# A change to a kernel

A Trainium2 kernel in raw Bass. Each change is traced through the code before it is run; then its result is given, and at the end why.

## The reference

~~~python
import numpy as np
import jax
import jax.numpy as jnp
def _softmax(x, axis=-1):
    return jax.nn.softmax(x, axis=axis)
def _gelu(x):
    return jax.nn.gelu(x, approximate=True)
def _silu(x):
    return jax.nn.silu(x)
def _sigmoid(x):
    return jax.nn.sigmoid(x)
def _layernorm(x, axis=-1, eps=1e-05):
    m = jnp.mean(x, axis=axis, keepdims=True)
    v = jnp.var(x, axis=axis, keepdims=True)
    return (x - m) / jnp.sqrt(v + eps)
def _scatter_add(tgt, idx, src, axis=0):
    return tgt.at[idx].add(src)
def _segment_sum(src, seg, n):
    return jax.ops.segment_sum(src, seg, n)
kernel_name = 'mk_macaron_d1_jaxref_r4_37a46c'
def setup_inputs(seed: int=0):
    np.random.seed(seed)
    _w = jnp.asarray
    def _L0_attn_setup():
        import jax, jax.numpy as jnp
        import numpy as np
        H = 16
        def _split_heads(t):
            B, N, D = t.shape
            return t.reshape(B, N, H, D // H).transpose(0, 2, 1, 3)
        key = jax.random.key(seed)
        ks = jax.random.split(key, 9)
        B, N, D = (4, 1024, 256)
        mk = lambda k, shape: jax.random.normal(k, shape, dtype=jnp.float32) * 0.02
        return {'x': jax.random.normal(ks[0], (B, N, D), dtype=jnp.float32), 'Wq': mk(ks[1], (D, D)), 'bq': mk(ks[2], (D,)), 'Wk': mk(ks[3], (D, D)), 'bk': mk(ks[4], (D,)), 'Wv': mk(ks[5], (D, D)), 'bv': mk(ks[6], (D,)), 'Wo': mk(ks[7], (D, D)), 'bo': mk(ks[8], (D,))}
    _L0_attn_in = _L0_attn_setup()
    def _L0_ffn_setup():
        import jax, jax.numpy as jnp
        import numpy as np
        E = 8
        K = 2
        CF = 1.25
        key = jax.random.key(seed)
        kx, kr, kg, ku, kd = jax.random.split(key, 5)
        D, F = (256, 1024)
        x = jax.random.normal(kx, (4, 512, D), dtype=jnp.float32)
        router_w = 0.02 * jax.random.normal(kr, (E, D), dtype=jnp.float32)
        wg = jax.random.normal(kg, (E, D, F), dtype=jnp.float32) / np.sqrt(D)
        wu = jax.random.normal(ku, (E, D, F), dtype=jnp.float32) / np.sqrt(D)
        wd = jax.random.normal(kd, (E, F, D), dtype=jnp.float32) / np.sqrt(F)
        return {'x': x, 'router_w': router_w, 'wg': wg, 'wu': wu, 'wd': wd}
    _L0_ffn_in = _L0_ffn_setup()
    _d = {'L0_attn_x': _L0_attn_in['x'], 'L0_attn_Wq': _L0_attn_in['Wq'], 'L0_attn_bq': _L0_attn_in['bq'], 'L0_attn_Wk': _L0_attn_in['Wk'], 'L0_attn_bk': _L0_attn_in['bk'], 'L0_attn_Wv': _L0_attn_in['Wv'], 'L0_attn_bv': _L0_attn_in['bv'], 'L0_attn_Wo': _L0_attn_in['Wo'], 'L0_attn_bo': _L0_attn_in['bo'], 'L0_ffn_router_w': _L0_ffn_in['router_w'], 'L0_ffn_wg': _L0_ffn_in['wg'], 'L0_ffn_wu': _L0_ffn_in['wu'], 'L0_ffn_wd': _L0_ffn_in['wd']}
    _x0 = _d['L0_attn_x']
    _d['L0_attn_x'] = jax.random.normal(jax.random.fold_in(jax.random.key(seed), 1), (4, 2048, 256), dtype=_x0.dtype)
    del _x0
    return _d
def reference(L0_attn_x, L0_attn_Wq, L0_attn_bq, L0_attn_Wk, L0_attn_bk, L0_attn_Wv, L0_attn_bv, L0_attn_Wo, L0_attn_bo, L0_ffn_router_w, L0_ffn_wg, L0_ffn_wu, L0_ffn_wd):
    def _L0_attn_ref(x, Wq, bq, Wk, bk, Wv, bv, Wo, bo):
        import jax, jax.numpy as jnp
        import numpy as np
        H = 16
        def _split_heads(t):
            B, N, D = t.shape
            return t.reshape(B, N, H, D // H).transpose(0, 2, 1, 3)
        B, N, D = x.shape
        d_head = D // H
        s = (d_head ** 0.5) ** (-0.25)
        q = _split_heads(x @ Wq + bq)
        _ = x @ Wk + bk
        v = _split_heads(x @ Wv + bv)
        q = jax.nn.softmax(q, axis=-1) * s
        k = jax.nn.softmax(q, axis=-2) * s
        ctx = jnp.einsum('bhnd,bhne->bhde', k, v)
        attn = jnp.einsum('bhnd,bhde->bhne', q, ctx)
        attn = attn.transpose(0, 2, 1, 3).reshape(B, N, D)
        return attn @ Wo + bo
    def _L0_ffn_ref(x, router_w, wg, wu, wd):
        import jax, jax.numpy as jnp
        import numpy as np
        E = 8
        K = 2
        CF = 1.25
        B, L, D = x.shape
        xf = x.reshape(-1, D)
        N = xf.shape[0]
        capacity = max(1, int(CF * N / E))
        logits = xf @ router_w.T
        probs = jax.nn.softmax(logits, axis=-1)
        topw, topi = jax.lax.top_k(probs, K)
        topw = topw / (topw.sum(-1, keepdims=True) + 1e-06)
        fe = topi.reshape(-1)
        fw = topw.reshape(-1)
        ft = jnp.repeat(jnp.arange(N), K)
        order = jnp.lexsort((-fw, fe))
        se, sw, st = (fe[order], fw[order], ft[order])
        counts = jax.ops.segment_sum(jnp.ones_like(se), se, num_segments=E)
        starts = jnp.cumsum(counts) - counts
        rank = jnp.arange(N * K) - starts[se]
        keep = rank < capacity
        pos = jnp.where(keep, rank, capacity)
        disp = jnp.zeros((E, capacity + 1, D), x.dtype).at[se, pos].set(xf[st])
        disp = disp[:, :capacity]
        g = jnp.einsum('ecd,edf->ecf', disp, wg)
        u = jnp.einsum('ecd,edf->ecf', disp, wu)
        eo = jnp.einsum('ecf,efd->ecd', jax.nn.silu(g) * u, wd)
        gathered = eo[se, jnp.minimum(pos, capacity - 1)]
        contrib = gathered * (sw * keep.astype(x.dtype))[:, None]
        out = jnp.zeros_like(xf).at[st].add(contrib)
        return out.reshape(B, L, D)
    x = L0_attn_x
    x = x + 0.5 * _L0_ffn_ref(_layernorm(x, axis=-1), L0_ffn_router_w, L0_ffn_wg, L0_ffn_wu, L0_ffn_wd)
    x = x + _L0_attn_ref(_layernorm(x, axis=-1), L0_attn_Wq, L0_attn_bq, L0_attn_Wk, L0_attn_bk, L0_attn_Wv, L0_attn_bv, L0_attn_Wo, L0_attn_bo)
    x = x + 0.5 * _L0_ffn_ref(_layernorm(x, axis=-1), L0_ffn_router_w, L0_ffn_wg, L0_ffn_wu, L0_ffn_wd)
    return x
_drawn_inputs = setup_inputs
def setup_inputs(seed=0):
    import zlib
    import numpy as np
    out = dict(_drawn_inputs(seed))
    spreads = {}
    factors = {'L0_attn_Wq': 26.057,
     'L0_attn_bq': 200.0,
     'L0_attn_Wv': 8.0,
     'L0_attn_bv': 5.917,
     'L0_attn_Wo': 6.276}
    for name, (base, spread) in spreads.items():
        noise = np.random.default_rng([zlib.crc32(name.encode()), seed]).standard_normal(out[name].shape)
        drawn = base * np.exp(spread * noise) if base else spread * noise
        out[name] = jnp.asarray(drawn.astype(out[name].dtype))
    for name, factor in factors.items():
        out[name] = (out[name] * factor).astype(out[name].dtype)
    return out
~~~

## The kernel

This version passes the check below. Parts that the changes do not touch are left out, as marked.

~~~python
import concourse.bass as bass
from concourse import mybir
from contextlib import ExitStack
from collections import namedtuple
def macaron_block(nc, x, wq, bq, wv, bv, wo, bo, router_w, wg, wu, wd, out):
    f32, f16, b16, i32, u32 = (mybir.dt.float32, mybir.dt.float16, mybir.dt.bfloat16,
                               mybir.dt.int32, mybir.dt.uint32)
    ALU, ACT, AX = mybir.AluOpType, mybir.ActivationFunctionType, mybir.AxisListType
    add, sub, mult = ALU.add, ALU.subtract, ALU.mult
    P = 128
    B, SEQ, D = x.shape
    N = B * SEQ
    E, _, F = wg.shape
    C = int(1.25 * N / E)
    NT = N // P
    KD = D // P
    FT = F // P
    H = 16
    DH = D // H
    HS = float((DH ** 0.5) ** -0.25)
    QTOP = 2.0 ** 14
    BT = SEQ // P
    QUADS = BT // 4
    ST = C // P
    CH = 4
    CW = C // CH
    HB = 4
    UNITS = FT * CH
    G4 = 4
    PAIR = 2 * G4
    STEPS = NT // PAIR
    TC = NT // G4
    LT = 8
    LP = NT // LT
    EPS = 1e-5
    XSCALE = 2.0 ** 10
    WTOP = 13
    LOOP_STEPS = 56
    HSHIFT = 2.0 ** -39
    ROUNDS = 15
    ONE = 1 << 23
    ROUND = 1.5 * 2.0 ** 23
    HALF = (P - 1) / 2
    xf = x.rearrange("b n d -> (b n) d")
    of = out.rearrange("b n d -> (b n) d")
    x_v = xf.rearrange("(t p) d -> p t d", p=P)
    o_v = of.rearrange("(t p) d -> p t d", p=P)
    ctx = ExitStack()
    with ctx:
        def sb(name, shape, dt):
            return ctx.enter_context(nc.sbuf_tensor(name, shape, dt))
        def sem(name):
            return ctx.enter_context(nc.semaphore(name))
        bank = [ctx.enter_context(nc.psum_tensor(f"bank{i}", [P, 512], f32)) for i in range(8)]
        RW = D + E
        rows_d = nc.dram_tensor("rows_d", [N, RW], f32, kind="Internal").ap()
        x1_d = nc.dram_tensor("x1_d", [N, D], f32, kind="Internal").ap()
        rows_v = rows_d[:, 0:D].rearrange("(t p) c -> p t c", p=P)
        weights_v = rows_d[:, D:RW].rearrange("(c g p) w -> p g c w", p=P, g=G4)
        x1_v = x1_d.rearrange("(t p) d -> p t d", p=P)
        xs = sb("xs", [P, NT, D], f32)
        flat = xs[:, :, :].rearrange("p t d -> p (t d)")
        hcols = FT * C
        hid = flat[:, 0:hcols].bitcast(f16).rearrange("p (a f c) -> p a f c", a=2, f=FT)
        stage = flat[:, hcols:hcols + ST * D].rearrange("p (s d) -> p s d", s=ST)
        rows = sb("rows", [P, 2, G4, 2 * D], f16)
        rows32 = rows[:, :, :, :].rearrange("p b t c -> p (b t c)").bitcast(f32).rearrange("p (b t c) -> p b t c", b=2, t=G4)
        xn = sb("xn", [P, 2, G4, D], f32)
        xt2 = sb("xt2", [P, 2, 2, 2 * KD, P], f16)
        bst = sb("bst", [P, 2, G4, 6], f32)
        mv = bank[1][:, 256:256 + 4 * G4].rearrange("p (r g s) -> p r g s", r=2, g=G4)
        mean_r = bank[1][:, 272:272 + 2 * G4].rearrange("p (r g) -> p r g", r=2)
        rstd = sb("rstd", [P, 2, G4], f32)
        nmean = sb("nmean", [P, 2, G4], f32)
        ident16 = sb("ident16", [P, P], f16)
        ident = sb("ident", [P, P], f32)
        sel8 = sb("sel8", [P, E], f32)
        same_e = sb("same_e", [P, P], f32)
        before_e = sb("before_e", [P, P], f32)
        edesc = sb("edesc", [P, E], f32)
        mhalf = sb("mhalf", [P, G4], f32)
        slot_a = sb("slot_a", [P, P, LT], b16)
        slot_b = sb("slot_b", [P, ST], f32)
        digit_f = sb("digit_f", [P, ROUNDS + 1], f32)
        cand_f = sb("cand_f", [P, ROUNDS + 1, 4], f32)
        cand_i = sb("cand_i", [P, ROUNDS + 1, 4], i32)
        rw8 = sb("rw8", [E, D], f32)
        rwa = sb("rwa", [P, 2], f32)
        rws = sb("rws", [P, 8], f32)
        rwh = sb("rwh", [E, 2, D], f16)
        rwT = sb("rwT", [P, 2, KD, E], f16)
        lg = sb("lg", [P, NT, E], f32)
        t1 = sb("t1", [P, NT, E], f32)
        t2 = sb("t2", [P, NT, E], f32)
        t3 = sb("t3", [P, NT, E], f32)
        v1 = sb("v1", [P, NT], f32)
        v2 = sb("v2", [P, NT], f32)
        wT = sb("wT", [P, 4 * P], f32)
        wS = sb("wS", [P, 4 * P], f32)
        kT = sb("kT", [P, 4 * P], f32)
        rT = sb("rT", [P, 4 * P], f32)
        cand = sb("cand", [P, 3, 4], i32)
        flags = sb("flags", [P, 3], f32)
        digit = sb("digit", [P, 1], f32)
        digit_at = sb("digit_at", [P, 1], i32)
        cnt = sb("cnt", [P, 3], f32)
        am4 = sb("am4", [P, 3, 4], f32)
        sc_all = sb("sc_all", [P, E, 6], f32)
        tot = sb("tot", [P, 4], f32)
        pos_a = sb("pos_a", [P, E, NT], b16)
        pos_b = sb("pos_b", [P, E, NT], b16)
        val = sb("val", [P, NT, 2], b16)
        pos_i = sb("pos_i", [P, NT], f32)
        hot_a = sb("hot_a", [P, 2, P, LT], b16)
        hot_b = sb("hot_b", [P, 2, LT, ST], b16)
        hot_v = sb("hot_v", [P, 2, LT, 2, ST], b16)
        id_next = sb("id_next", [P, ST], u32)
        id_cur = sb("id_cur", [P, ST], u32)
        w_next = sb("w_next", [P, ST], f32)
        w_tmp = sb("w_tmp", [P, ST], f32)
        w_fac = sb("w_fac", [P, ST], f32)
        v3 = sb("v3", [P, NT], f32)
        v4 = sb("v4", [P, NT], f32)
        raw_gu = sb("raw_gu", [P, 2, KD * F], f32)
        raw_d = sb("raw_d", [P, KD * F], f32)
        raw = [raw_gu[:, 0, :], raw_gu[:, 1, :], raw_d[:, :]]
        wgu = [sb(f"w16_{m}", [P, 2, KD, F], f16) for m in "gu"]
        wdn = sb("w16_d", [P, 2, FT, D], f16)
        am = sb("am", [P, 3], f32)
        am_top = sb("am_top", [3, 1], f32)
        sc_next = sb("sc_next", [P, 6], f32)
        sc_cur = sb("sc_cur", [P, 6], f32)
        gat_w = sb("gat", [P, ST, RW], f32)
        gat = gat_w[:, :, :].rearrange("p s c -> p (s c)").bitcast(f16).rearrange("p (s c) -> p s c", s=ST)
        xT = sb("xT", [P, 2 * KD, C], f16)
        unit_buf = sb("unit_buf", [P, G4 * 2 * D], f32)
        reached = xn[:, 0, 0:2, :].rearrange("p t d -> p (t d)")
        act_s = unit_buf[:, 0:2 * CW].rearrange("p (b c) -> p b c", b=2)
        h32 = unit_buf[:, 2 * CW:(2 + HB) * CW].rearrange("p (b c) -> p b c", b=HB)
        wq32 = sb("wq32", [P, KD, D], f32)
        wv32 = sb("wv32", [P, KD, D], f32)
        wo32 = sb("wo32", [P, KD, D], f32)
        wq16 = sb("wq16", [P, 2, KD, D], f16)
        bq32 = sb("bq32", [2, D], f32)
        bq_part = kT[0:2, KD * P:KD * P + D].bitcast(f16).rearrange("p (a d) -> p a d", a=2)
        bq16 = sb("bq16", [2, D], f16)
        bq_max = sb("bq_max", [2, 1], f32)
        bq_one = sb("bq_one", [2, P], f16)
        bo_b = sb("bo_b", [P, D], f32)
        bv_p = sb("bv_p", [P, KD], f32)
        same_h = sb("same_h", [P, P], f32)
# ... lines 152 to 181 left out
        def ffn_sems(p):
            names = ("loaded kept stat_ready rstd_ready xn_ready hi_ready lo_ready stored0 stored1 turned turned_ok cent_ready "
                     "logit_ready logit_out dstep ex_ready w_ready wt_turned counted compared ranked offset_ready "
                     "third_ready third_counted slots_ready back_turned hot_a_ready hot_b_ready hot_v_ready piece_used ids_ready "
# ... lines 186 to 193 left out
        class Chain:
            def __init__(self, eng, sm):
                self.eng, self.sm, self.base, self.n = eng, sm, 0, 0
            def mark(self, ins):
                self.n += 1
                return ins.then_inc(self.sm, 1)
            def wait(self):
                self.eng.wait_ge(self.sm, self.base + self.n)
            def step(self, ins):
                self.mark(ins)
                self.wait()
            def enter(self, i, per):
                self.start, self.per = self.base + self.n, per
                self.base, self.n = self.start + i * per, 0
            def leave(self, trips):
                assert self.n == self.per, (self.n, self.per)
                self.base, self.n = self.start + trips * self.per, 0
        gathered = [sem(f"gathered{j}") for j in range(ST // 2)]
        turned = [sem(f"rows_turned{j}") for j in range(ST // 2)]
# ... lines 213 to 215 left out
        at = namedtuple("AttentionSems", at_names)(*(sem(f"at_{n}") for n in at_names))
# ... lines 217 to 223 left out
        def scales(ch, v, a, s, inv):
            ch.step(v.tensor_scalar_max(s, a, 2.0 ** -20))
            ch.step(v.tensor_scalar(s.bitcast(i32), s.bitcast(i32), 0x7F800000, None, ALU.bitwise_and))
            ch.step(v.tensor_scalar(s.bitcast(i32), s.bitcast(i32), -1.0, float((254 + WTOP) * ONE), mult, add))
            ch.step(v.tensor_scalar(inv.bitcast(i32), s.bitcast(i32), -1.0, float(254 * ONE), mult, add))
# ... lines 229 to 244 left out
        def bc(ap, axis, n):
            ap = ap.unsqueeze(axis)
            shape = list(ap.shape)
            shape[axis] = n
            return ap.to_broadcast(shape)
        def col(ap, i, n=1):
            return ap[:, i:i + n] if isinstance(i, int) else ap[:, bass.ds(i, n)]
# ... lines 252 to 270 left out
        def route_part(ap, h):
            return ap[:, 0:PAIR * FIRST] if h == 0 else ap[:, PAIR * FIRST:NT]
        def in_batches(b):
            return not isinstance(b, int) or 0 <= b < B
        at_rows = [rows[:, 0], rows[:, 1]]
        spare_w = wgu[0][:, :, :, :].rearrange("p a k f -> p (a k f)").rearrange("p (b t c) -> p b t c", b=2, t=G4)
        at_rows += [spare_w[:, 0], spare_w[:, 1]]
        at_xt = [xt2[:, :, :, :, :].rearrange("p h t c n -> p (h t) c n"),
                 wgu[1][:, :, :, :].rearrange("p a k f -> p (a k f)")[:, 0:G4 * 2 * D].rearrange(
                     "p (t c n) -> p t c n", t=G4, c=2 * KD)]
        def turned_by(q):
            b, j = q
            return 16 * (QUADS // 2 * b + j // 2 + 1)
        xt2_flat = xt2[:, :, :, :, :].rearrange("p h t c n -> p h (t c n)")
        FIRST = STEPS - 2
        TURN_BANK = (0, 3)
        SPLIT_FROM = 2
        AMAX_TURN, AMAX_SPREAD = 0, 1
        AMAX_AT = {7 + 2 * k: (k // 4, k % 4) for k in range(12)}
        PIECE_AT = {6 + 2 * i: i for i in range(LP)}
        PE_PIECE_AT = {u + 3: i for u, i in PIECE_AT.items()}
        @block.gpsimd
        def _(pool):
            gs = Chain(pool, s_gstep)
            gs.mark(pool.memset(ident[:, :], 0.0))
            gs.step(pool.memset(ident16[:, :], 0.0))
            for m in (ident, ident16):
                gs.mark(pool.affine_select(out=m[:, :], in_=m[:, :], compare_op=ALU.not_equal, fill=1.0, base=0,
                                           pattern=[[-1, P]], channel_multiplier=1))
            for S in sems:
                for sm, n in ((S.stored0, 16), (S.stored1, 16), (S.turned_ok, 2), (S.lo_ready, 2), (S.logit_out, 1),
                              (S.s_ready, 2), (S.h32_ready, 2), (S.h_ready, HB), (S.d_out, 2), (S.d_ready, 1),
                              (S.piece_used, 2)):
                    pool.sem_inc(sm, n)
            pool.sem_inc(at.x2, 2)
            small = dict(allow_small_or_imprecise_dtypes=True)
            gs.mark(pool.iota(edesc[:, :], [[-1, E]], base=E, channel_multiplier=0, **small))
            gs.step(pool.memset(mhalf[:, :], -0.5))
            gs.mark(pool.iota(slot_a[:, :, :], [[1, P], [0, LT]], base=0, channel_multiplier=0, **small))
            gs.mark(pool.iota(slot_b[:, :], [[P, ST]], base=P, channel_multiplier=0, **small))
            gs.mark(pool.iota(val[:, :, 0], [[1, NT]], base=1, channel_multiplier=0, **small))
            gs.mark(pool.iota(val[:, :, 1], [[0, NT]], base=0, channel_multiplier=1, **small))
            for r in range(ROUNDS):
                gs.mark(pool.memset(digit_f[:, r:r + 1], 4.0 ** (ROUNDS - 1 - r)))
            gs.mark(pool.memset(digit_f[:, ROUNDS:], 0.0))
            gs.step(pool.iota(cand_f[:, :, :], [[0, ROUNDS + 1], [1, 4]], base=0, channel_multiplier=0, **small))
            gs.step(pool.tensor_tensor(cand_f[:, :, :], cand_f[:, :, :], bc(digit_f[:, :], 2, 4), mult))
            gs.mark(pool.tensor_copy(cand_i[:, :, :], cand_f[:, :, :]))
            pool.wait_ge(s_boot, 2)
            gs.step(pool.affine_select(out=before_e[:, :], in_=same_e[:, :], compare_op=ALU.is_gt, fill=0.0, base=0,
                                       pattern=[[1, P]], channel_multiplier=-1))
            pool.sem_inc(s_const, 1)
            def list_piece(S, n, i):
                r, at = i % 2, slice(i * LT, (i + 1) * LT)
                pool.wait_ge(S.hot_b_ready, LP * n + i + 1)
                pool.tensor_tensor(hot_v[:, r], bc(hot_b[:, r], 2, 2), bc(val[:, at, :], 3, ST), mult).then_inc(S.hot_v_ready, 1)
            def gather(S, n):
                pool.wait_ge(S.ids_ready, n + 1)
                settle(pool)
                for s in range(ST):
                    pool.indirect_dma_start(
                        out=gat_w[:, s, :], out_offset=None, in_=rows_d,
                        in_offset=bass.IndirectOffsetOnAxis(ap=id_next[:, s:s + 1], axis=0),
                        bounds_check=N - 1).then_inc(gathered[s // 2], 16)
            def expert(S, e, dst, last):
                if not last:
                    for i in range(LP):
                        list_piece(S, e + 1, i)
                    gather(S, e + 1)
                for s in range(ST):
                    pool.wait_ge(S.d_out, ST * e + s + 1 + 2)
                    settle(pool)
                    pool.indirect_dma_start(
                        out=dst, out_offset=bass.IndirectOffsetOnAxis(ap=id_cur[:, s:s + 1], axis=0),
                        in_=stage[:, s, :], in_offset=None, bounds_check=N - 1, compute_op=add).then_inc(S.added, 16)
                pool.wait_ge(S.added, 16 * ST * e + 16 * ST)
                pool.sem_inc(S.landed, 1)
            def ffn(S, dst, head, beside):
# ... lines 349 to 351 left out
                def low(q, r):
                    pool.wait_ge(S.hi_ready, q + 1)
                    pool.tensor_tensor(rows[:, r, :, D:2 * D], xn[:, r, :, :], rows[:, r, :, 0:D],
                                       sub).then_inc(S.lo_ready, 1)
                def step(i, beside):
                    power(2 * i + 1, 1)
                    low(2 * i, 0)
                    beside(2 * i)
                    power(2 * i + 2, 0)
                    low(2 * i + 1, 1)
                    beside(2 * i + 1)
# ... lines 363 to 385 left out
            def norm_low(b, j):
                pool.wait_ge(at.hi, QUADS * b + j + 1)
                pool.tensor_tensor(at_rows[j][:, :, D:2 * D], xn[:, j % 2, :, :], at_rows[j][:, :, 0:D],
                                   sub).then_inc(at.lo, 1)
            def queries_low(b, j):
                pool.wait_ge(at.qhi, QUADS * b + j + 1)
                pool.tensor_tensor(qrow[:, j % 2, :, D:2 * D], qb[:, j % 2], qrow[:, j % 2, :, 0:D],
                                   sub).then_inc(at.qlo, 1)
            def keys_low(b, j):
                pool.wait_ge(at.ekhi, QUADS * b + j + 1)
                pool.tensor_tensor(ekrow[:, j % 2, :, D:2 * D], ekb[:, j % 2], ekrow[:, j % 2, :, 0:D],
                                   sub).then_inc(at.eklo, 1)
# ... lines 398 to 411 left out
        def _(sp):
# ... lines 413 to 415 left out
            def pair(ap, i):
                return col(ap, i * PAIR, PAIR)
            def store_rows(S, i):
                for b in range(2):
                    sp.wait_ge(S.lo_ready, 2 * i + b + 1 + 2)
                    sp.dma_start(col(rows_v, i * PAIR + b * G4, G4), rows32[:, b]).then_inc((S.stored0, S.stored1)[b], 16)
            def load_x(loaded, src_v, i):
                sp.dma_start(pair(xs, i), pair(src_v, i)).then_inc(loaded, 16)
            def load_quad(loaded, src_v, q):
                sp.dma_start(col(xs, q * G4, G4), col(src_v, q * G4, G4)).then_inc(loaded, 16)
# ... lines 426 to 441 left out
            def load_raw(S, n):
                src = raw_src(n)
                sp.wait_ge(gathered[ST // 2 - 1], 32 * (n + S.first))
# ... lines 445 to 448 left out
            def turn_rows(S, n, units=None):
                for s in range(ST):
# ... lines 451 to 461 left out
            def experts(S):
                sp.wait_ge(S.w_ready, 2)
                for g in range(G4):
                    sp.dma_start(weights_v[:, g], wT[:, g * P:(g + 1) * P].rearrange(
# ... lines 466 to 482 left out
            def keep(q):
                sp.wait_ge(at.x2, 2 * q + 2 + 2)
                settle(sp)
                sp.dma_start(col(o_v, q * G4, G4), col(xs, q * G4, G4)).then_inc(sems[1].kept, 16)
# ... lines 487 to 527 left out
            last = (B - 1) * QUADS
            turn_q(B - 1, QUADS - 1)
            keep(last - 2)
            keep(last - 1)
            for i in range(3):
                store_rows(sems[1], i)
            keep(last)
            keep(last + 1)
            store_rows(sems[1], 3)
            keep(last + 2)
            store_rows(sems[1], 4)
            keep(last + 3)
# ... lines 540 to 545 left out
        def _(act):
# ... lines 547 to 549 left out
            def ffn_in(S, head, beside):
# ... lines 551 to 559 left out
                def logits_out(i):
                    act.wait_ge(S.logit_ready, 4 * i + 4)
                    act.activation(col(lg, PAIR * i, PAIR).rearrange("p t e -> p (t e)"), bank[2][:, 0:PAIR * E], ACT.Copy,
                                   scale=rws[:, 6:7]).then_inc(S.logit_out, 1)
                def step(i, beside):
                    high(i, 0)
                    turned(2 * i - 1)
                    logits_out(i - 1)
                    beside(2 * i)
                    high(i, 1)
                    turned(2 * i)
                    beside(2 * i + 1)
# ... lines 572 to 606 left out
            def expert(S, e, last):
                act.wait_ge(S.cur_ready, e + 1)
                for u in range(UNITS):
# ... lines 610 to 612 left out
                    if u in (1, 3):
                        if u == 1:
                            act.wait_ge(S.raw_d, 16 * e + 16)
                            act.wait_ge(S.d_ready, ST * e + 1)
                        split_hi(2, u // 2, S.d_hi)
                unit_hi(S, e, UNITS - 1)
                for s in range(ST):
                    act.wait_ge(S.d_ready, ST * e + s + 1 + 1)
# ... lines 621 to 626 left out
                    if not last and 0 <= k < 4:
# ... lines 628 to 649 left out
            def norm_x(b, j):
# ... lines 651 to 653 left out
                for g in range(G4):
                    last = act.activation(xn[:, r, g, :], tiles(xs, G4 * q + g, 1)[:, 0], ACT.Identity,
                                          scale=rstd[:, r, g:g + 1], bias=nmean[:, r, g:g + 1])
                last.then_inc(at.xn, 1)
# ... lines 658 to 712 left out
        def _(dve):
            bs = Chain(dve, s_boot)
            dve.wait_ge(s_gstep, 4)
            bs.step(dve.tensor_reduce(sel8[:, :], ident[:, :].rearrange("p (t e) -> p e t", e=E), AX.X, add))
            bs.step(dve.tensor_copy(same_e[:, :].rearrange("p (t e) -> p t e", e=E), bc(sel8[:, :], 1, TC)))
# ... lines 718 to 725 left out
            def router(n):
# ... lines 727 to 732 left out
                if n == 1:
                    dve.wait_ge(s_boota, 1)
                    bs.step(dve.scalar_tensor_tensor(rwh[:, 1, :], rw8[:, :], rws[0:E, 0:1], rwh[:, 0, :], mult, sub))
# ... lines 736 to 739 left out
            def attention_constants():
                dve.wait_ge(s_boota, 2)
                bs.mark(dve.scalar_tensor_tensor(wq16[:, 1, :, :], wq32[:, :, :], rws[:, 1:2], wq16[:, 0, :, :], mult, sub))
                bs.step(dve.scalar_tensor_tensor(bq_part[:, 1], bq32[:, :], rws[0:2, 1:2], bq_part[:, 0], mult, sub))
                bs.step(dve.tensor_scalar(bq_part[:, 1], bq_part[:, 1], ident[0:2, 1:2], None, mult))
                bs.mark(dve.scalar_tensor_tensor(bq16[:, :], bq_part[:, 0], ident[0:2, 0:1], bq_part[:, 1], mult, add))
                bs.mark(dve.memset(ones[:, :], 1.0))
                bs.mark(dve.memset(bq_one[:, :], XSCALE))
                bs.step(dve.tensor_reduce(sel_h[:, :], ident[:, :].rearrange("p (h d) -> p h d", d=DH), AX.X, add))
                bs.step(dve.tensor_copy(same_h[:, :].rearrange("p (h d) -> p h d", d=DH), bc(sel_h[:, :], 2, DH)))
# ... lines 750 to 759 left out
            def weight_scales(S, ch, n):
                kept = col(sc_all, n)[:, 0]
# ... lines 762 to 767 left out
            def split_lo(m, h, done):
                r, hi, lo = halves(m, h)
                dve.scalar_tensor_tensor(lo, r, sc_next[:, m:m + 1] if m < 2 else sc_cur[:, 2:3], hi,
                                         mult, sub).then_inc(done, 1)
            def ffn_in(S, ch, wait_x, head, beside):
# ... lines 773 to 777 left out
                def moments(r):
                    ch.wait()
# ... lines 780 to 782 left out
                def variance(r):
                    ch.wait()
                    dve.tensor_scalar(rstd[:, r, :], mv[:, r, :, 1], EPS, XSCALE ** -2, add, mult).then_inc(S.stat_ready, 1)
# ... lines 786 to 788 left out
                def norm(i, r, tile):
                    if tile == 0:
                        dve.wait_ge(S.lo_ready, 2 * i + r + 1)
                    ins = dve.scalar_tensor_tensor(xn[:, r, tile, :], tiles(xs, i * PAIR + r * G4 + tile, 1)[:, 0],
                                                   rstd[:, r, tile:tile + 1],
                                                   mean_r[:, r, tile:tile + 1].to_broadcast([P, D]), mult, sub)
# ... lines 795 to 806 left out
                def step(i, beside):
                    for r in range(2):
                        turn(i, r)
                        beside(4 * i + 2 * r + 1)
                        beside(4 * i + 2 * r + 2)
# ... lines 812 to 823 left out
                ch.wait()
                for tile in range(G4):
                    norm(STEPS - 1, 1, tile)
            def route(S, ch):
                def top_two(h):
                    lgs, mask, ex, rest = (route_part(t, h) for t in (lg, t2, t1, t3))
                    m1, m2, m3, m4 = (route_part(t, h) for t in (v1, v2, v3, v4))
                    ed = bc(edesc[:, :], 1, PAIR * (FIRST if h == 0 else STEPS - FIRST))
                    dve.wait_ge(S.logit_out, (FIRST if h == 0 else STEPS) + 1)
                    ch.step(dve.tensor_reduce(m1, lgs, AX.X, ALU.max))
                    dve.tensor_tensor(lgs, lgs, bc(m1, 2, E), sub).then_inc(S.cent_ready, 1)
                    dve.wait_ge(S.cent_ready, h + 1)
                    ch.step(dve.scalar_tensor_tensor(mask, lgs, 0.0, ed, ALU.is_equal, mult))
                    ch.step(dve.tensor_reduce(m2, mask, AX.X, ALU.max))
                    ch.step(dve.tensor_tensor(mask, mask, bc(m2, 2, E), ALU.is_equal))
                    dve.wait_ge(S.ex_ready, h + 1)
                    ch.mark(dve.scalar_tensor_tensor(rest, mask, -2.0, ex, mult, add))
                    ch.step(dve.tensor_reduce(m1, ex, AX.X, add))
# ... lines 842 to 844 left out
                    ch.mark(dve.tensor_tensor(second, rest, bc(m3, 2, E), ALU.is_equal))
                    ch.step(dve.scalar_tensor_tensor(m4, m3, 1.0, m1, add, mult))
                    ch.mark(dve.tensor_tensor(second, second, ed, mult))
                    ch.step(dve.tensor_scalar(m4, m4, 1e-6, None, add))
                    ch.mark(dve.tensor_reduce(m2, second, AX.X, ALU.max))
                    ch.step(dve.reciprocal(m4, m4))
                    ch.mark(dve.tensor_tensor(second, second, bc(m2, 2, E), ALU.is_equal))
                    ch.step(dve.tensor_tensor(m1, m1, m4, mult))
                    ch.mark(dve.tensor_tensor(mask, mask, second, add))
                    ch.step(dve.tensor_tensor(ex, ex, bc(m1, 2, E), mult))
# ... lines 855 to 868 left out
                def rounds(i):
                    for k in range(3):
# ... lines 871 to 873 left out
                        for j, o in enumerate((kT[:, :], rT[:, :])):
                            c = dve.tensor_scalar(o, wS[:, :], cand[:, k, j + 1:j + 2].bitcast(f32), None, ALU.is_ge, add,
# ... lines 876 to 882 left out
                        ch.step(dve.tensor_scalar(flags[:, :], bank[4][:, 0:3], float(C), None, ALU.is_ge, add,
                                                  accum_out=digit[:, :]))
                        ch.step(dve.tensor_scalar(digit_at[:, :], digit[:, :], col(digit_f, r), None, mult))
                        ch.step(dve.scalar_tensor_tensor(cand[:, (k + 1) % 3, :], col(cand_i, r + 1)[:, 0], digit_at[:, :],
                                                         cand[:, k, 0:1].to_broadcast([P, 4]), ALU.bitwise_or,
                                                         ALU.bitwise_or))
                trips = (ROUNDS // 3 - 1) // 2
                with dve.Fori(0, trips) as i:
                    ch.enter(i, 2 * (9 + 3 * (not S.scaled)))
                    rounds(2 * i)
                    rounds(2 * i + 1)
                    ch.leave(trips)
                if not S.scaled:
                    ch.wait()
                    dve.tensor_reduce(am[:, :], am4[:, :, :], AX.X, ALU.max).then_inc(S.amax_ready, 1)
                rounds(ROUNDS // 3 - 1)
                thr = cand[:, 0, 0:1].bitcast(f32)
                ch.mark(dve.tensor_scalar(kT[:, :], wS[:, :], thr, None, ALU.is_gt, add, accum_out=cnt[:, 0:1]))
                dve.tensor_scalar(rT[:, :], wS[:, :], thr, None, ALU.is_equal, add,
                                  accum_out=cnt[:, 1:2]).then_inc(S.ranked, 1)
                if not S.scaled:
                    weight_top(S, 0)
                dve.wait_ge(S.offset_ready, 1)
                ch.mark(dve.tensor_scalar(tot[:, 0:1], bank[4][:, 0:1], -1.0, float(C), mult, add))
                ch.step(dve.tensor_copy(tot[:, 1:2], bank[4][:, 1:2]))
                ch.step(dve.tensor_tensor_scan(wS[:, :], rT[:, :], rT[:, :], tot[:, 1:2], add, ALU.max))
                ch.step(dve.scalar_tensor_tensor(rT[:, :], wS[:, :], tot[:, 0:1], rT[:, :], ALU.is_le, mult))
                ch.step(dve.tensor_tensor(kT[:, :], kT[:, :], rT[:, :], add))
                dve.tensor_tensor_scan(wS[:, :], kT[:, :], kT[:, :], 0.0, add, ALU.max).then_inc(S.ranked, 1)
                dve.wait_ge(S.offset_ready, 2)
                ch.step(dve.tensor_scalar(tot[:, 2:3], bank[4][:, 2:3], HALF, None, add))
                dve.scalar_tensor_tensor(rT[:, :], wS[:, :], tot[:, 2:3], kT[:, :], add, mult).then_inc(S.slots_ready, 1)
                weight_scales(S, ch, 0)
                dve.wait_ge(S.back_turned, 1)
                positions(ch, 0, 1)
            def positions(ch, e, n):
                t, p = pos_i[:, :].unsqueeze(2) if n == 1 else t2[:, :, 0:n], pos_b[:, e:e + n, :].rearrange("p e t -> p t e")
                back = bank[5][:, :].rearrange("p (t e) -> p t e", e=E)[:, :, e:e + n]
                ch.step(dve.tensor_scalar(t, back, 1.0 / P, ROUND, mult, add))
                ch.step(dve.tensor_scalar(p, t, ROUND, float(P), sub, mult))
                ch.step(dve.scalar_tensor_tensor(pos_a[:, e:e + n, :].rearrange("p e t -> p t e"), back, HALF, p, add, sub))
            def list_piece(S, n, i):
                r, at = i % 2, slice(i * LT, (i + 1) * LT)
                pa, pb = (col(a[:, :, at], n)[:, 0] for a in (pos_a, pos_b))
                dve.wait_ge(S.piece_used, LP * n + i + 1)
                dve.tensor_tensor(hot_b[:, r], bc(slot_b[:, :], 1, LT), bc(pb, 2, ST),
                                  ALU.is_equal).then_inc(S.hot_b_ready, 1)
                dve.tensor_tensor(hot_a[:, r], bc(pa, 1, P), slot_a[:, :, :], ALU.is_equal).then_inc(S.hot_a_ready, 1)
                if isinstance(n, int) and n == 0:
                    dve.wait_ge(S.hot_b_ready, i + 1)
                    dve.tensor_tensor(hot_v[:, r], bc(hot_b[:, r], 2, 2), bc(val[:, at, :], 3, ST),
                                      mult).then_inc(S.hot_v_ready, 1)
            def list_read(S, ch, n):
                dve.wait_ge(S.piece_used, LP * n + LP + 2)
                ch.step(dve.tensor_scalar(w_tmp[:, :], bank[6][:, 0:ST], 1.0, float(P), ALU.max, mult))
                dve.scalar_tensor_tensor(id_next[:, :], bank[6][:, ST:2 * ST], -float(P), w_tmp[:, :], add,
                                         add).then_inc(S.ids_ready, 1)
                ch.mark(dve.tensor_scalar(w_next[:, :], bank[6][:, 0:ST], 1.0, 0.5 / (HSHIFT * XSCALE), ALU.min, mult))
            def unit(S, e, u):
                dve.wait_ge(S.u_ready, UNITS * e + u + 1)
                dve.wait_ge(S.s_ready, UNITS * e + u + 1 + 2)
                dve.wait_ge(S.h_ready, UNITS * e + u + 1)
                dve.scalar_tensor_tensor(h32[:, u % HB, :], bank[2 + u % 2][:, 0:CW], sc_cur[:, 4:5], act_s[:, u % 2, :],
                                         mult, mult).then_inc(S.h32_ready, 1)
            def unit_lo(S, e, u):
                f, c = divmod(u, CH)
                dve.wait_ge(S.hhi_ready, UNITS * e + u + 1)
                dve.tensor_tensor(hid[:, 1, f, c * CW:(c + 1) * CW], h32[:, u % HB, :],
                                  hid[:, 0, f, c * CW:(c + 1) * CW], sub).then_inc(S.h_ready, 1)
            def expert(S, ch, e, last):
                n = e + 1
                dve.wait_ge(S.scales_ready, e + 1)
                ch.mark(dve.tensor_copy(sc_cur[:, 2:3], sc_next[:, 2:3]))
                ch.mark(dve.tensor_scalar(sc_cur[:, 4:5], sc_next[:, 0:1], HSHIFT, None, mult))
                ch.mark(dve.tensor_scalar(sc_cur[:, 5:6], sc_next[:, 3:4], sc_next[:, 4:5], sc_next[:, 5:6], mult, mult))
                ch.wait()
                dve.tensor_scalar(sc_cur[:, 3:4], sc_next[:, 3:4], 1.0 / XSCALE, None, mult).then_inc(S.cur_ready, 1)
                for u in range(UNITS):
                    unit(S, e, u)
                    if u:
                        unit_lo(S, e, u - 1)
                    if u in (2, 4):
                        dve.wait_ge(S.d_hi, 2 * e + u // 2)
                        split_lo(2, u // 2 - 1, S.d_lo)
                    if u == 5:
                        dve.wait_ge(S.landed, e + 1)
# ... lines 969 to 972 left out
                    if last:
# ... lines 974 to 982 left out
                if not last:
                    if not S.scaled:
                        ch.wait()
# ... lines 986 to 1008 left out
            def attention_start():
# ... lines 1010 to 1015 left out
                ch.mark(dve.scalar_tensor_tensor(bvo[:, :, :], bc(bo_b[:, :], 1, KD), 1.0 / (H * HS), bvo[:, :, :], mult, add))
            def stats(b, j):
# ... lines 1018 to 1027 left out
                ch.wait()
# ... lines 1029 to 1031 left out
                ch.wait()
                dve.tensor_scalar(nmean[:, r, :], mv[:, r, :, 0], -1.0, None, mult)
                dve.tensor_scalar(rstd[:, r, :], mv[:, r, :, 1], EPS, XSCALE ** -2, add, mult).then_inc(at.stat, 1)
            def finish(b, j):
                q = QUADS * b + j
                for k in range(2):
# ... lines 1038 to 1040 left out
                    dve.scalar_tensor_tensor(x_k, bank[6 + k][:, :].rearrange("p (t d) -> p t d", t=2), mx2[:, 4:5],
                                             x_k, mult, add).then_inc(at.x2, 1)
# ... lines 1043 to 1046 left out
            def center(b, j):
# ... lines 1048 to 1052 left out
                ch.wait()
                wait_for(dve, at.qlo, q - 1)
                for k in range(2):
                    i = dve.tensor_tensor(q3[:, part[k]], by_head(bank[2 + k][:, :]), bc(qmax[:, part[k]], 2, DH), sub)
                i.then_inc(at.cent, 1)
            def sum_heads(b, j):
                dve.wait_ge(at.ex, QUADS * b + j + 1)
                ch.step(dve.tensor_reduce(qsum, heads_of(j), AX.X, add))
            def soften(b, j):
                q3 = heads_of(j)
                ch.step(dve.reciprocal(qsum, qsum))
                dve.scalar_tensor_tensor(q3, q3, HS * QTOP, bc(qsum, 2, DH), mult, mult).then_inc(at.qs, 1)
            def m2_ctx(m):
                dve.wait_ge(at.ctx, m + 1)
                dve.tensor_tensor(ctm, bank[6][:, 0:KD * P].rearrange("p (k d) -> p k d", k=KD),
                                  bc(same_h[:, :], 1, KD), mult).then_inc(at.ctm, 1)
            def m2_out(m):
                dve.wait_ge(at.a, m + 2)
                for k in range(KD):
                    ch.mark(dve.scalar_tensor_tensor(m2f[:, k, :], bank[7][:, k * D:(k + 1) * D], zr[:, k:k + 1],
                                                     bvo[:, k, :], mult, add))
                ch.wait()
# ... lines 1075 to 1082 left out
            def m2_lo(m):
                dve.wait_ge(at.m_hi, m + 1)
                dve.scalar_tensor_tensor(m2h[:, 1], m2f, mx2[:, 2:3], m2h[:, 0], mult, sub).then_inc(at.m_lo, 1)
# ... lines 1086 to 1140 left out
        def _(pe):
# ... lines 1142 to 1148 left out
            for a in range(2):
                for k in range(KD):
                    o = (a * KD + k) * E
                    last = pe.transpose(bank16[7][:, o:o + E], rwh[:, a, k * P:(k + 1) * P], ident16[0:E, 0:E])
            last.then_inc(s_bootpe, 1)
# ... lines 1154 to 1176 left out
                def step(i, beside):
                    logits(2 * i - 1, 1)
                    turn(2 * i, 0)
                    beside(2 * i)
                    pe.wait_ge(S.logit_out, i + 1)
                    logits(2 * i, 0)
                    turn(2 * i + 1, 1)
                    beside(2 * i + 1)
# ... lines 1185 to 1192 left out
                    step(i, nothing)
                logits(2 * STEPS - 1, 1)
            def weight_turn(S, n):
                pe.wait_ge(S.amax_ready, 2 * n + 1)
                pe.transpose(bank[7][0:3, 0:P], am[:, :], ident[:, :]).then_inc(S.amax_all, 1)
            def weight_spread(S, n):
                pe.wait_ge(S.amax_ready, 2 * n + 2)
                pe.matmul(bank[7][:, P:P + 3], am_top[:, :].to_broadcast([3, P]), ident[0:3, 0:3], start=True,
                          stop=True).then_inc(S.amax_all, 1)
            def route(S):
                pe.wait_ge(s_const, 1)
                pe.wait_ge(S.w_ready, 2)
                back = bank[5][:, :].rearrange("p (c g e) -> p g c e", g=G4, e=E)
                for g in range(G4):
                    last = pe.transpose(bank[3][:, g * P:(g + 1) * P], wT[:, g * P:(g + 1) * P], ident[:, :])
                last.then_inc(S.wt_turned, 1)
                with pe.Fori(0, ROUNDS) as r:
                    pe.wait_ge(S.compared, r + 1)
                    pe.wait_ge(S.third_counted, r + 1)
                    pe.matmul(bank[4][:, 0:3], same_e[:, :], cnt[:, 0:3], start=True, stop=True).then_inc(S.counted, 1)
                if not S.scaled:
                    weight_turn(S, 0)
                pe.wait_ge(S.ranked, 1)
                pe.matmul(bank[4][:, 0:1], same_e[:, :], cnt[:, 0:1], start=True, stop=True)
                pe.matmul(bank[4][:, 1:2], before_e[:, :], cnt[:, 1:2], start=True, stop=True).then_inc(S.offset_ready, 1)
                if not S.scaled:
                    weight_spread(S, 0)
                pe.wait_ge(S.ranked, 2)
                pe.matmul(bank[4][:, 2:3], before_e[:, :], wS[:, 4 * P - 1:4 * P], start=True,
                          stop=True).then_inc(S.offset_ready, 1)
                pe.wait_ge(S.slots_ready, 1)
                for g in range(G4):
                    last = pe.transpose(back[:, g], rT[:, g * P:(g + 1) * P], ident[:, :])
                last.then_inc(S.back_turned, 1)
            def list_piece(S, n, i):
                pe.wait_ge(S.hot_a_ready, LP * n + i + 1)
                pe.wait_ge(S.hot_v_ready, LP * n + i + 1)
                for t in range(LT):
                    last = pe.matmul(bank[6][:, 0:2 * ST], hot_a[:, i % 2, :, t],
                                     hot_v[:, i % 2, t].rearrange("p v s -> p (v s)"),
                                     start=(i == 0 and t == 0), stop=(i == LP - 1 and t == LT - 1))
                last.then_inc(S.piece_used, 1)
            def expert(S, e, last):
                n = e + 1
                for u in range(UNITS):
                    f, c = divmod(u, CH)
                    if u < CH:
                        for j in range(-(-u * CW // (2 * P)), -(-(u + 1) * CW // (2 * P))):
                            pe.wait_ge(turned[j], 32 * (e + S.first) + 32)
                    if u in (0, UNITS // 2):
                        pe.wait_ge(S.gu_lo, 4 * e + (2 if u == 0 else 4))
                    for m, (free, done) in enumerate(((S.s_ready, S.g_ready), (S.h32_ready, S.u_ready))):
                        pe.wait_ge(free, UNITS * e + u + 1)
                        for j, (a, w) in enumerate(HALVES):
                            for k in range(KD):
                                mm = pe.matmul(bank[2 * m + u % 2][:, 0:CW], wgu[m][:, w, k, f * P:(f + 1) * P],
                                               xT[:, a * KD + k, c * CW:(c + 1) * CW],
                                               start=(j == 0 and k == 0), stop=(j == 2 and k == KD - 1))
                        mm.then_inc(done, 1)
                    if not last and u in PE_PIECE_AT:
                        list_piece(S, n, PE_PIECE_AT[u])
                pe.wait_ge(S.d_lo, 2 * e + 2)
                for s in range(ST):
                    chunk = ((s + 1) * P - 1) // CW
                    pe.wait_ge(S.h_ready, UNITS * e + UNITS - CH + chunk + 1 + HB)
                    pe.wait_ge(S.d_out, ST * e + s + 1)
                    for f in range(FT):
                        for j, (a, w) in enumerate(HALVES):
                            mm = pe.matmul(bank[4 + s % 2][:, 0:D], hid[:, a, f, s * P:(s + 1) * P], wdn[:, w, f, :],
                                           start=(f == 0 and j == 0), stop=(f == FT - 1 and j == 2))
                    mm.then_inc(S.d_ready, 1)
                    if not last and not S.scaled and s == AMAX_TURN:
                        weight_turn(S, n)
                    if not last and not S.scaled and s == AMAX_SPREAD:
                        weight_spread(S, n)
            def ffn(S, head, beside):
                ffn_in(S, head, beside)
# ... lines 1270 to 1400 left out
~~~

## The check

Each version is built for the chip and then run in the instruction-level simulator with its race detector on. The run must end, and the outputs must be finite and agree with the reference within bounds. A version can fail by a data race, a semaphore race, a deadlock, NaN or inf, wrong values, a read of memory that it has not written, or a refusal by the build. The simulator fills memory that was never written with NaN and refuses most reads of bytes that still belong to an earlier tile. The race detector takes semaphore waits and drains, with what follows from them, as order. Queue order serves between TensorE's matmuls and transposes, except in the row-tile case below; on another engine it does not order a compute instruction's write after an earlier compute instruction's read, whatever the distance. It also counts as data races, when nothing orders them, two engines on one PSUM bank and 32-partition quadrant, reads included; two matmuls from different row tiles of one tiling mode into one bank and quadrant; and two Pool instructions in which different Q7 cores both read or both write the same 16 partitions, the cores being counted from each operand's start partition. A wait on an engine's compute instruction covers its earlier compute instructions. Most reads of SBUF or PSUM bytes last written under another tensor's name are refused, padding included.

## Change 1, to the kernel above

~~~diff
--- before.py
+++ after.py
@@ -52,11 +52,11 @@
         def sem(name):
             return ctx.enter_context(nc.semaphore(name))
         bank = [ctx.enter_context(nc.psum_tensor(f"bank{i}", [P, 512], f32)) for i in range(8)]
-        RW = D + E
+        RW = D + 16
         rows_d = nc.dram_tensor("rows_d", [N, RW], f32, kind="Internal").ap()
         x1_d = nc.dram_tensor("x1_d", [N, D], f32, kind="Internal").ap()
         rows_v = rows_d[:, 0:D].rearrange("(t p) c -> p t c", p=P)
-        weights_v = rows_d[:, D:RW].rearrange("(c g p) w -> p g c w", p=P, g=G4)
+        weights_v = rows_d[:, D:D + E].rearrange("(c g p) w -> p g c w", p=P, g=G4)
         x1_v = x1_d.rearrange("(t p) d -> p t d", p=P)
         xs = sb("xs", [P, NT, D], f32)
         flat = xs[:, :, :].rearrange("p t d -> p (t d)")
~~~

### Trace

1. Hunk, first line: `RW` goes from `D + E` = 264 to `D + 16` = 272. This widens `rows_d` to [8192, 272] and `gat_w` to [128, 10, 272], and changes the row pitch of the f16 view `gat` from 528 to 544 elements. Hunk, second line: `weights_v` now takes columns `D:D + E` = 256:264 in place of `D:RW`. No semaphore, bank or loop count changes.

2. Shapes. B·SEQ gives N = 8192, E = 8, C = int(1.25·8192/8) = 1280, ST = 10, NT = 64. `rows_v` stays on `rows_d[:, 0:D]`, 256 columns. `weights_v` is 8 columns wide, as before. Its `"(c g p) w -> p g c w"` splits 8192 rows into c = 16, g = 4, p = 128. `sp.dma_start(weights_v[:, g], wT[:, g * P:(g + 1) * P]...` supplies 128 values per partition for each g, and 16·8 = 128. Had the old slice stayed, 16·16 = 256 would not match, so the second edit closes that count.

3. Alignment. A `rows_d` row was 1056 bytes and is now 1088 bytes, both multiples of 4 and of 32. A slot of `gat` starts at s·1088 bytes: 0, 1088, ..., 9792. A DMA transpose wants 32-byte alignment by the Trainium skill's DMA page (DMA: Bandwidth & Descriptors), and 1088 = 34·32 keeps whatever the base offset gives. The body of `turn_rows` is left out, so its columns cannot be confirmed. The offset of the weights inside a row is still D.

4. Space. `gat` grows by 10·8·4 = 320 bytes, from 10560 to 10880 per partition. Adding the printed tensors: xs 65536; rows, xn and xt2 20480; small constants, slots, candidates and router data about 7200; lg, t1 to t3 and v1, v2 8704; wT to rT 8192; positions, lists and hot arrays about 8700; raw 24576; the three fp16 weights 24576; gat 10880; xT 10240; unit_buf 8192; the attention tensors shown about 11500. That comes to roughly 208,600 bytes of about 208 KiB. Further tensors such as `ones`, `sel_h` and `mx2` are declared in lines left out, so the total cannot be formed. A build refusal over 320 bytes is possible but not shown.

5. Who writes columns 264 to 271 of `rows_d`? The tensor is `kind="Internal"`, so it holds no input data. `store_rows` writes `col(rows_v, i * PAIR + b * G4, G4)`, which is columns 0 to 255. Its trips i = 0, ..., 7 cover tiles 0–7, ..., 56–63, all within those columns. `experts` writes `weights_v[:, g]` for g = 0 to 3, which is columns 256 to 263. No printed write reaches the last eight columns, and both named views now exclude them. Code left out in `sp` could in principle write through `rows_d` directly, but the diff adds no such write. Before the change no column past 263 existed, so the old code could not have addressed them by constant.

6. Who reads them? `gather` issues `pool.indirect_dma_start(out=gat_w[:, s, :], ..., in_=rows_d, in_offset=bass.IndirectOffsetOnAxis(ap=id_next[:, s:s + 1], axis=0)`. The output is 272 columns wide and the source is the whole row, so each index fetches 1088 bytes. For s = 0, 128 rows are fetched, each with 32 bytes at offset 1056 that nothing wrote. It is the same for s = 5 and s = 9, and again on every later expert, in both FFN passes.

7. Does any wait or bound keep that read away? `pool.wait_ge(S.ids_ready, n + 1)` orders the list of ids. `bounds_check=N - 1` limits the row, not the column. Whatever ids are chosen, between 0 and 8191, each row has the same eight unwritten columns. The read happens on every schedule.

8. Could the padding be harmless because nobody computes with it? The weight columns stay at D to D+7 and the data at 0 to D−1, so the values used could well stay right. The check, however, counts the read itself: never-written memory is filled with NaN, and a read of memory that the version has not written is a failure. The gather is such a read, even if its tail in `gat_w` is never consumed. The NaN also lands in SBUF, but the refused read comes first.

9. Order elsewhere. The `gathered[s // 2]` increments remain 16 each, two per semaphore, so `32 * (n + S.first)` in `load_raw` still fits. No race or hang arises from the hunk.

10. Weighing. The certain fault is the first FFN's first gather, which reads 32 unwritten bytes per row of `rows_d`. The unformed SBUF total is the lesser risk, earlier if real but only possible. The forecast is a failure by a read of never-written memory.

Verdict before the run: it reads memory that it has not written, or goes out of bounds (chance of passing: 10 in 100).

### Result

The version produced NaN or inf.

~~~text
NonfiniteError: rows_d has 1024 nan elements, 2.941176470588235% of the runs that the gather moves
~~~

## Trying a fix

Step 6 found it: the 1024 NaN elements of rows_d are one gather's 128 rows times the eight columns 264 to 271, and 8 of 272 is the printed 2.94%. The padding needs one write, ordered before every gather, without another semaphore.

~~~diff
--- before.py
+++ after.py
@@ -302,5 +302,6 @@
                               (S.s_ready, 2), (S.h32_ready, 2), (S.h_ready, HB), (S.d_out, 2), (S.d_ready, 1),
                               (S.piece_used, 2)):
-                    pool.sem_inc(sm, n)
+                    if S is not sems[0] or sm is not S.stored0:
+                        pool.sem_inc(sm, n)
             pool.sem_inc(at.x2, 2)
             small = dict(allow_small_or_imprecise_dtypes=True)
@@ -320,4 +321,5 @@
             gs.step(pool.affine_select(out=before_e[:, :], in_=same_e[:, :], compare_op=ALU.is_gt, fill=0.0, base=0,
                                        pattern=[[1, P]], channel_multiplier=-1))
+            pool.wait_ge(sems[0].stored0, 16)
             pool.sem_inc(s_const, 1)
             def list_piece(S, n, i):
@@ -414,4 +416,7 @@
             sp.dma_start(wq32[:, :, :], wq.rearrange("(k p) d -> p k d", p=P)).then_inc(s_rwld, 16)
             sp.dma_start(bq32[:, :], bq.unsqueeze(0).to_broadcast([2, D])).then_inc(s_rwld, 16)
+            sp.wait_ge(s_gstep, 6)
+            sp.dma_start(rows_d[:, D + E:RW].rearrange("(t p) c -> p t c", p=P),
+                         bc(edesc[:, :], 1, NT)).then_inc(sems[0].stored0, 16)
             def pair(ap, i):
                 return col(ap, i * PAIR, PAIR)
~~~

One DMA fills columns 264 to 271 of all 8192 rows with finite values. Its 16 on stored0 of sems[0] replaces Pool's initial 16, so later counts stay equal. Pool waits for it before any low half, hence before any row store or gather. The risks are left-out waits on stored0, the broadcast source, and left-out readers of gat_w. The likely outcome is a pass. Chance of passing: 80 in 100.

The patched version passed the check.

The run confirms that eight written columns let the gathers pass, and that no left-out wait on `stored0` broke; it was not run on a chip. The patch cures the read of unwritten columns and keeps the wide row. If no left-out line uses those columns, it changes no value that the kernel computes. It gives up some early freedom: SP waits for `edesc`, and Pool holds `s_const` for the DMA. "Without another semaphore" rests on nothing printed. Gathering only the first `D + E` columns is another place, untested.

## Why change 1 failed

The rule comes from the message: the simulator tests the source elements that a gather moves and raises `NonfiniteError` when they hold NaN. Before the change `RW = D + E` let `rows_v` and `weights_v` together tile the row, and those two views protected the gather of whole rows.

On a chip (not run) the eight columns would hold whatever HBM held, copied to `gat_w`. The data and weights keep their places in the row, so likely only the checker objects. The consumers in `turn_rows` and the weight read are left out, so the printed code does not fully settle this.

The trace in hindsight. Steps 5 to 7 decided it. The cause was reached, but its report was not. Step 8 is false in "The NaN also lands in SBUF, but the refused read comes first": the message is a non-finite value found in the gather's source `rows_d`, not a refusal of unwritten memory. Step 10 repeats this in "a failure by a read of never-written memory". The result settles step 4's open doubt, since the build went through, and step 5's about left-out writers: those columns were NaN. Step 3 rested on the left-out body of `turn_rows`; the patched version keeps the pitch of 272 and passes, which bears out its values on the simulator.

To carry over. When the row of an internal DRAM tensor is widened, compare the columns its writers cover with the columns an indirect gather moves. Padding that no one uses is still moved, and if nothing wrote it, as in this f32 tensor, this simulator reports it as NaN in the source.
